# A change to a kernel

A Trainium2 kernel in Tile. Each change is traced through the code before it is run; then its result is given, and at the end why.

## The inputs

From the reference program:

~~~python
kernel_name = 'mk_conv_attn_hybrid_d2_conv_nhwc96_b0d37e'
~~~

The reference program's inputs, by name, type and shape:

~~~text
x: float32 [4, 64, 64, 96]
L0_conv_ln_gamma: float32 [96]
L0_conv_ln_beta: float32 [96]
L0_conv_W_in: float32 [96, 4896]
L0_conv_b_in: float32 [4896]
L0_conv_W_out: float32 [96, 96]
L0_conv_b_out: float32 [96]
L1_attn_Wqkv: float32 [96, 288]
L1_attn_bqkv: float32 [288]
L1_attn_Wff: float32 [96, 96]
L1_attn_bff: float32 [96]
L1_ffn_W1: float32 [384, 96]
L1_ffn_b1: float32 [384]
L1_ffn_W2: float32 [96, 384]
L1_ffn_b2: float32 [96]
~~~

## The kernel

This version passes the check below. Parts that the changes do not touch are left out, as marked.

~~~python
from contextlib import ExitStack
import concourse.bass as bass
import concourse.tile as tile
from concourse import mybir
from concourse.masks import make_identity
from concourse._compat import with_exitstack
F32 = mybir.dt.float32
F32R = mybir.dt.float32r
F16 = mybir.dt.float16
F8 = mybir.dt.float8e5
AF = mybir.ActivationFunctionType
ALU = mybir.AluOpType
AX = mybir.AxisListType
P = 128
B, H, W, C = 4, 64, 64, 96
# ... lines 16 to 22 left out
NCG = C // 32
NSH = S // 4
NT = NCG * NSH
# ... lines 26 to 57 left out
):
# ... lines 59 to 61 left out
    const = ctx.enter_context(tc.tile_pool(name="const", bufs=1))
    big = ctx.enter_context(tc.tile_pool(name="big", bufs=2))
    work = ctx.enter_context(tc.tile_pool(name="work", bufs=2))
    small = ctx.enter_context(tc.tile_pool(name="small", bufs=4))
    psum = ctx.enter_context(tc.tile_pool(name="psum", bufs=1, space=PSUM))
# ... lines 67 to 75 left out
        return psum.tile(shape, F32, tag=tag, name=name, bufs=BANKS[tag])
# ... lines 77 to 89 left out
    def load_x(b, i):
        t = xt[b, i] = sb("x", [P, J, C], F32, f"x_{b}_{i}")
        nc.sync.dma_start(t, x_v[b, i])
    def load_gx(b, i):
        t = gxt[b, i] = sb("gx", [P, J, C], F32, f"gx_{b}_{i}")
# ... lines 95 to 98 left out
    def load_raw(tag, c0, n):
        t = sb(tag, [P, n], F32, f"raw{c0}")
        nc.sync.dma_start(t[0:C, :], w_in[:, c0 : c0 + n])
        nc.sync.dma_start(t[C:P, :], w_in[64:C, c0 : c0 + n])
        return t
    raw0 = load_raw("cha", 0, A0)
    raws = [load_raw("chb", c0, C * S) for c0 in (B0, A0, C0)]
# ... lines 106 to 108 left out
    brow = sb("bu", [3 * NCG, 32 * S], F32, "brow")
    for k, c0 in enumerate((B0, A0, C0)):
        nc.scalar.dma_start(
            brow[k * NCG : (k + 1) * NCG, :],
            b_in[c0 : c0 + C * S].rearrange("(g n) -> g n", g=NCG),
        )
    brow2 = sb("bu", [2 * NCG, 32], F32, "brow2")
    for k, c0 in enumerate((2 * C, 0)):
        nc.scalar.dma_start(
            brow2[k * NCG : (k + 1) * NCG, :],
            b_in[c0 : c0 + C].rearrange("(g n) -> g n", g=NCG),
        )
    gam = const.tile([C, 1], F32, name="gam")
    nc.scalar.dma_start(gam, ln_gamma.unsqueeze(1))
    bet = const.tile([C, 1], F32, name="bet")
    nc.scalar.dma_start(bet, ln_beta.unsqueeze(1))
    b_dug = const.tile([C, 3], F32, name="b_dug")
    for k in range(3):
        nc.scalar.dma_start(b_dug[:, k : k + 1], b_in[k * C : (k + 1) * C].unsqueeze(1))
    ident = const.tile([P, P], F32, name="ident")
    make_identity(nc, ident)
    ones = const.tile([P, P], F32, name="ones")
    nc.gpsimd.memset(ones, 1.0)
    def blocks(name, heads, width, value):
        t = const.tile([C, heads, width], F32, name=name)
        nc.gpsimd.memset(t, value)
        nc.gpsimd.affine_select(
            out=t, in_=t, compare_op=ALU.is_ge, fill=0.0, base=0,
            pattern=[[-width, heads], [0, width]], channel_multiplier=1,
        )
        nc.gpsimd.affine_select(
            out=t, in_=t, compare_op=ALU.is_ge, fill=0.0, base=width - 1,
            pattern=[[width, heads], [0, width]], channel_multiplier=-1,
        )
        return t.rearrange("p h d -> p (h d)")
    third = blocks("third", G, GR, 1.0 / GR)
    mhalf = const.tile([P, J], F32, name="mhalf")
    nc.gpsimd.memset(mhalf, -0.5)
    fold = const.tile([P, 32], F32, name="fold")
    nc.gpsimd.tensor_tensor(fold, ident[:, 0:32], ident[:, 32:64], ALU.add)
    nc.gpsimd.tensor_tensor(fold, fold, ident[:, 64:96], ALU.add)
    nc.gpsimd.tensor_tensor(fold, fold, ident[:, 96:128], ALU.add)
    hmask = blocks("hmask", HEADS, D, D ** -0.5)
    yg = const.tile([CA, TC], F32, name="yg")
    nc.gpsimd.memset(yg[C:CA, :], 1.0)
    xa_t, xal_t = [], []
    for r in range(2):
        t = const.tile([P, J, CA], F32, tag=f"xa{r}", name=f"xa{r}")
        nc.gpsimd.memset(t[:, :, C:CA], 1.0)
        xa_t.append(t)
        t = const.tile([CA, J, P], F32, tag=f"xal{r}", name=f"xal{r}")
        nc.gpsimd.memset(t[C:CA], 1.0)
        xal_t.append(t)
    w_o = const.tile([CA, C], F32, name="w_o")
    w_qkv = const.tile([CA, 3 * C], F32, name="w_qkv")
    w_ff = const.tile([C, C], F32, name="w_ff")
    w_qt = const.tile([CA, CA], F32, name="w_qt")
    kvff = const.tile([CA, C], F32, name="kvff")
    w1_q = const.tile([C, HID], F8, name="w1_q")
    w2_q = const.tile([P, NK, C], F8, name="w2_q")
    b1_q = const.tile([P, NK], F32, name="b1_q")
    b2_q = const.tile([P, C], F32, name="b2_q")
    w1_sb = sb("hq", [P, NK, C], F32, "w1_sb")
    w2_sb = sb("xn2", [C, HID], F32, "w2_sb")
    b1_sb = sb("hr", [NK, P], F32, "b1_sb")
    b2_sb = sb("y16", [P, C], F32, "b2_sb")
    nc.gpsimd.memset(w_qt[C:CA, :], 0.0)
    nc.gpsimd.memset(w_qt[C:CA, C:CA], 1.0)
    def load_late():
        nc.sync.dma_start(w_o[0:C, :], w_out)
        nc.sync.dma_start(w_o[C:CA, :], b_out.unsqueeze(0))
        nc.sync.dma_start(w_qkv[0:C, :], wqkv)
        nc.sync.dma_start(w_qkv[C:CA, :], bqkv.unsqueeze(0))
        nc.sync.dma_start(w_ff, wff)
        nc.sync.dma_start(kvff[C:CA, :], bff.unsqueeze(0))
        nc.sync.dma_start(w1_sb, w1.rearrange("(m p) k -> p m k", p=P))
        nc.sync.dma_start(w2_sb, w2)
        nc.sync.dma_start(b1_sb, b1.rearrange("(m p) -> m p", p=P))
        nc.sync.dma_start(b2_sb, b2.partition_broadcast(P))
    def split_low(dst, src, engine):
        engine.tensor_tensor(dst[:, 1], src, dst[:, 0].bitcast(F32), ALU.subtract)
    def split_copies(hi, lo, mixed):
        nc.sync.dma_start(mixed[0:64].bitcast(F32), hi[0:64].bitcast(F32))
        nc.sync.dma_start(mixed[64:P].bitcast(F32), lo[0:64].bitcast(F32))
    def project(ps, wt, split):
        xs, xl = split
        for n, mv in enumerate((xs, xs, xl)):
            nc.tensor.matmul(ps, lhsT=wt[:, n], rhs=mv, start=(n == 0), stop=(n == 2))
    w_dug = const.tile([P, 3, 3 * C], F32R, name="w_dug")
    w_bac = [const.tile([P, 3, NCG, NSH * P], F32R, name=f"w_{k}") for k in range(3)]
    b_bac = const.tile([P, NSH, 3, NCG], F32, name="b_bac")
    b_rep = const.tile([P, 2, NCG], F32, name="b_rep")
    w_rep = sb("rep", [P, 3, 2 * NCG, P], F32R, "w_rep")
    def cols(k, sh):
        return (
            w_bac[k][:, :, :, sh * P : (sh + 1) * P].rearrange("k n g (s c) -> k n g s c", s=4),
            raws[k].rearrange("k (g c s) -> k g s c", g=NCG, s=S)[:, :, sh * 4 : (sh + 1) * 4],
        )
    def high_dug():
# ... lines 208 to 221 stand in the diff
    def low(k, sh, engine):
        split_low(*cols(k, sh), engine)
    bias_v = {}
    def bias_rows():
        row = bias_v[0] = sb("bu", [3 * NCG, NSH * P], F32, "bias")
        nc.vector.tensor_copy(
            row.rearrange("g (s c) -> g s c", s=S), brow.rearrange("g (c s) -> g s c", s=S)
        )
        row = bias_v[1] = sb("bu", [2 * NCG, P], F32, "bias2")
        nc.vector.tensor_copy(
            row.rearrange("g (q c) -> g q c", q=4),
            brow2.unsqueeze(1).to_broadcast([2 * NCG, 4, 32]),
        )
    def bias_turn():
        ps = bias_v[2] = bank("M", [P, NSH + 1, 3 * NCG], "bias_ps")
        for sh in range(NSH):
            nc.tensor.transpose(
                ps[:, sh, :], bias_v[0][:, sh * P : (sh + 1) * P], ident[: 3 * NCG, : 3 * NCG]
            )
        nc.tensor.transpose(ps[:, NSH, 0 : 2 * NCG], bias_v[1], ident[: 2 * NCG, : 2 * NCG])
    def bias_out():
        ps = bias_v[2]
        nc.vector.tensor_copy(b_bac.rearrange("p h k g -> p h (k g)"), ps[:, 0:NSH])
        nc.vector.tensor_copy(b_rep.rearrange("p k g -> p (k g)"), ps[:, NSH, 0 : 2 * NCG])
    def weights_attention():
        ps = bank("M", [C, CA], "wq_ps")
        nc.tensor.transpose(ps, w_qkv[:, 0:C], ident[:CA, :CA])
        nc.vector.tensor_copy(w_qt[0:C, :], ps)
    def weights_ffn1():
        ps = bank("M", [C, HID], "w1_ps")
        for m in range(NK):
            nc.tensor.transpose(ps[:, m * P : (m + 1) * P], w1_sb[:, m, :], ident)
        nc.vector.tensor_copy(w1_q, ps, saturate=False)
    def weights_ffn2():
        ps = bank("M", [P, NK, C], "w2_ps")
        for m in range(NK):
            nc.tensor.transpose(ps[:, m, :], w2_sb[:, m * P : (m + 1) * P], ident[:C, :C])
        nc.vector.tensor_copy(w2_q, ps, saturate=False)
    def weights_bias():
        ps = bank("M", [P, NK], "b1_ps")
        nc.tensor.transpose(ps, b1_sb, ident[:NK, :NK])
        b1_8 = small.tile([P, NK], F8, tag="b1_8", name="b1_8", bufs=1)
        nc.vector.tensor_copy(b1_8, ps, saturate=False)
        nc.vector.tensor_copy(b1_q, b1_8)
        b2_8 = small.tile([P, C], F8, tag="b2_8", name="b2_8", bufs=1)
        nc.vector.tensor_copy(b2_8, b2_sb, saturate=False)
# ... lines 268 to 274 stand in the diff
            for j in range(J):
                nc.vector.bn_stats(st[:, j, :], src[:, j, :])
            for j in range(J):
                nc.vector.bn_aggr(self.mv[:, j, :], st[:, j, :])
        def rstd(self, shift=True):
            self.r = small.tile([P, J], F32, tag="rstd", name=f"rstd_{self.nm}")
            nc.gpsimd.tensor_scalar(self.r, self.mv[:, :, 1], self.eps, None, ALU.add)
            self.root()
            if not shift:
                return
            self.nmr = small.tile([P, J], F32, tag="nmr", name=f"nmr_{self.nm}")
            nc.gpsimd.tensor_scalar(self.nmr, self.mv[:, :, 0], -1.0, None, ALU.mult)
            nc.gpsimd.tensor_tensor(self.nmr, self.nmr, self.r, ALU.mult)
        def offset(self):
            self.r = small.tile([P, J], F32, tag="rstd", name=f"rstd_{self.nm}")
            nc.vector.tensor_scalar(self.r, self.mv[:, :, 1], self.eps, None, ALU.add)
        def root(self):
            nc.gpsimd.tensor_tensor(self.r, self.r, mhalf, ALU.pow)
        def apply(self, dst, src):
            for j in range(J):
                nc.scalar.activation(
                    dst[:, j, 0:C], src[:, j, :], AF.Identity,
                    bias=self.nmr[:, j : j + 1], scale=self.r[:, j : j + 1],
                )
        def apply_vector(self, dst, src):
            for j in range(J):
                nc.vector.tensor_scalar(
                    dst[:, j, 0:C], src[:, j, :], self.mv[:, j, 0:1], self.r[:, j : j + 1],
                    ALU.subtract, ALU.mult,
                )
    class Plan:
        HOP = 0.15
        LOOK = 0.3
        def __init__(self, rings, free=None):
            self.rings, self.jobs = rings, []
            self.taken = {r: [] for r in rings}
            self.time = dict(free or {})
            self.rank = 0
        def job(self, engine, cost, fn, *args, after=(), take=(), free=(), late=0.0):
            j = dict(
                engine=engine, cost=cost, fn=fn, args=args, take=take, free=free, late=late,
                after=[a for a in after if a], tail=None, end=None, rank=self.rank,
            )
            self.jobs.append(j)
            return j
        def hold(self, buffer):
            self.taken[buffer.split(":")[0]].append(buffer)
        def run(self, fill=None):
            for j in self.jobs:
                j["next"] = []
            for j in self.jobs:
                for a in j["after"]:
                    a["next"].append(j)
            def tail(j):
                if j["tail"] is None:
                    j["tail"] = j["cost"] + j["late"] + max(
                        (self.HOP + tail(n) for n in j["next"]), default=0.0
                    )
                return j["tail"]
            taken, back = self.taken, {}
            todo = list(self.jobs)
            while todo:
                best = None
                for n, j in enumerate(todo):
                    if any(a["end"] is None for a in j["after"]):
                        continue
                    t = self.time.get(j["engine"], 0.0)
                    for a in j["after"]:
                        hop = 0.0 if a["engine"] == j["engine"] else self.HOP
                        t = max(t, a["end"] + a["late"] + hop)
                    full = False
                    for b in j["take"]:
                        r = b.split(":")[0]
                        if len(taken[r]) >= self.rings[r]:
                            k = taken[r][-self.rings[r]]
                            full = full or k not in back
                            t = max(t, back.get(k, 0.0) + self.HOP)
                    if full:
                        continue
                    key = (t, j["rank"], -tail(j), n)
                    if best is None or t < best[0][0] - self.LOOK or (
                        t < best[0][0] + self.LOOK and key[1:] < best[0][1:]
                    ):
                        best = key, j
                (t, _, _, n), j = best
# ... lines 360 to 366 stand in the diff
                print("%6.2f %5.2f %-6s %s %s"%(t, j["cost"], e, getattr(j["fn"],"__name__","?")+str(j["args"][:1] if j["args"] and isinstance(j["args"][0],int) else ""), j["rank"]))
                for b in j["take"]:
                    taken[b.split(":")[0]].append(b)
                for b in j["free"]:
                    back[b] = j["end"] + j["late"]
    steps = {}
    def at(step, fn, *args):
        steps.setdefault(step, []).append((fn, args))
    gn = {}
    class GroupNorm:
        def __init__(self, b):
            self.b, self.turned = b, {}
            self.mv = small.tile([C, 2], F32, tag="gmv", name=f"gmv_{b}", bufs=2)
        def transpose(self, n, tag, name):
            self.ps = bank(tag, [C, TC], f"{name}_ps_{self.b}_{n}")
            for j in range(J):
                nc.tensor.transpose(
                    self.ps[:, j * P : (j + 1) * P], gxt[self.b, n][:, j, :], ident
                )
        def turn(self, n, tag):
            self.transpose(n, tag, "gx")
            self.turned[n] = self.ps
        def stats(self, n):
            if n == 0:
                self.st = small.tile([C, NCH, 6], F32, tag="gst", name="gst_0", bufs=1)
            nc.vector.bn_stats(self.st[:, n, :], self.turned[n])
        def aggregate(self):
            nc.vector.bn_aggr(self.mv, self.st)
        def first(self):
            self.transpose(0, "M", "gc")
            t = small.tile([C, 1], F32, tag="gc", name=f"gc_{self.b}", bufs=2)
            nc.scalar.activation(self.ps, self.ps, AF.Copy, accum_out=t)
            self.c = small.tile([C, 1], F32, tag="gmc", name=f"gmc_{self.b}", bufs=2)
            nc.scalar.activation(self.c, t, AF.Copy, scale=-1.0 / TC)
            self.s = small.tile([C, 2, NCH], F32, tag="gsq", name=f"gsq_{self.b}", bufs=2)
        def sums(self, n):
            self.transpose(n, "M", "gx")
            for k, fn in enumerate((AF.Identity, AF.Square)):
                nc.scalar.activation(
                    self.ps, self.ps, fn, bias=self.c if k == 0 else 0.0,
                    accum_out=self.s[:, k, n : n + 1],
                )
        def moments(self):
            t = small.tile([C, 2], F32, tag="gt", name=f"gt_{self.b}", bufs=2)
            nc.vector.tensor_reduce(t, self.s, AX.X, ALU.add)
            nc.vector.tensor_scalar_mul(t, t, 1.0 / L)
            nc.gpsimd.tensor_tensor(self.mv[:, 0:1], t[:, 0:1], self.c, ALU.subtract)
            nc.gpsimd.tensor_tensor(t[:, 0:1], t[:, 0:1], t[:, 0:1], ALU.mult)
            nc.gpsimd.tensor_tensor(self.mv[:, 1:2], t[:, 1:2], t[:, 0:1], ALU.subtract)
        def mean(self):
            ps = bank("M", [C, 2], f"gm_ps_{self.b}")
            nc.tensor.matmul(ps[:, 0:1], lhsT=third, rhs=self.mv[:, 0:1], start=True, stop=True)
            self.m = small.tile([C, 2], F32, tag="gm", name=f"gm_{self.b}", bufs=2)
            nc.vector.tensor_copy(self.m[:, 0:1], ps[:, 0:1])
            w = small.tile([C, 1], F32, tag="gw", name=f"gw_{self.b}", bufs=2)
            nc.vector.tensor_tensor(w, self.mv[:, 0:1], ps[:, 0:1], ALU.subtract)
            engine = nc.gpsimd if self.b else nc.vector
            engine.tensor_tensor(w, w, w, ALU.mult)
            engine.tensor_tensor(w, w, self.mv[:, 1:2], ALU.add)
            self.w = w
        def root(self):
            ps = bank("M", [C, 2], f"gv_ps_{self.b}")
            nc.tensor.matmul(ps[:, 0:1], lhsT=third, rhs=self.w, start=True, stop=True)
            v = small.tile([C, 1], F32, tag="gv", name=f"gv_{self.b}", bufs=2)
            nc.vector.tensor_scalar(v, ps[:, 0:1], 1e-5, None, ALU.add)
            nc.gpsimd.tensor_tensor(self.m[:, 1:2], v, mhalf[0:C, 0:1], ALU.pow)
        def diagonal(self, k0=0, k1=2):
            if k0 == 0:
                self.dg = small.tile([C, 2, C], F32, tag="gdg", name=f"gdg_{self.b}", bufs=1)
            for k in range(k0, k1):
                nc.scalar.activation(
                    self.dg[:, k, :], ident[0:C, 0:C], AF.Copy, scale=self.m[:, k : k + 1]
                )
        def spread(self, k0=0, k1=2):
            ps = self.spread_ps = bank("M", [P, k1 - k0, C], f"gmr{k0}_ps_{self.b}")
            nc.tensor.matmul(
                ps.rearrange("p k c -> p (k c)"), lhsT=ones[0:C, :],
                rhs=self.dg[:, k0:k1].rearrange("p k c -> p (k c)"), start=True, stop=True,
            )
        def spread_out(self, k0=0, k1=2):
            if k0 == 0:
                t = self.t = small.tile([P, 2, C], F32, tag="gmr", name=f"gmr_{self.b}", bufs=2)
                gn[self.b] = [t[:, k, :].unsqueeze(1).to_broadcast([P, J, C]) for k in range(2)]
            nc.scalar.copy(self.t[:, k0:k1, :], self.spread_ps)
    def group_norm(b, s0):
        q = {}
        def make():
            q["g"] = GroupNorm(b)
            q["g"].first()
        def call(name, *args):
            getattr(q["g"], name)(*args)
# ... lines 458 to 471 left out
    class Front:
        def __init__(self, b, i):
            self.b, self.i, self.nm = b, i, f"{b}_{i}"
            self.ln = LayerNorm(1e-3, f"c_{self.nm}")
            self.wd = {}
        def centre(self, engine):
# ... lines 478 to 481 left out
        def stats(self):
            self.ln.stats(self.t)
        def apply(self):
            self.ln.apply(self.t, self.t)
# ... lines 486 to 491 left out
        def upper(self):
            self.xs = sb("xs", [P, TC], F32R, f"xs_{self.nm}")
            nc.scalar.copy(self.xs[0:C, :], self.ps)
        def low(self):
# ... lines 496 to 502 left out
        def proj(self, k):
            self.ps = bank("M", [C, TC], f"dug{k}_ps_{self.nm}")
            project(self.ps, w_dug[:, :, k * C : (k + 1) * C], split[self.b, self.i])
        def d_out(self):
            self.dd = sb("dd", [C, 2, TC], F32, f"dd_{self.nm}")
            nc.scalar.activation(self.dd[:, 0], self.ps, AF.Identity, bias=b_dug[:, 2:3])
            rep[self.b, self.i] = sb("rep", [P, 2, NCG, TC], F32, f"rep_{self.nm}")
# ... lines 510 to 513 left out
        def low_in_place(self, n):
# ... lines 515 to 517 left out
            dst, c0, c1 = ((xs[C:P], 64, C), (xl[0:64], 0, 64), (xl[64:P], 0, 64))[n]
            nc.vector.tensor_tensor(dst, self.ps[c0:c1], xs[c0:c1].bitcast(F32), ALU.subtract)
        def wide(self, k, cg):
            ps = self.wd[k, cg] = bank("M", [P, TC], f"wide{k}{cg}_ps")
            project(ps, w_rep[:, :, k * NCG + cg], split[self.b, self.i])
        def wide_d(self, cg):
            if cg == 0:
                rep[self.b, self.i] = sb("rep", [P, 2, NCG, TC], F32, f"rep_{self.nm}")
            nc.scalar.activation(
                rep[self.b, self.i][:, 0, cg], self.wd[0, cg], AF.Identity,
                bias=b_rep[:, 0, cg : cg + 1],
            )
        def wide_du(self, cg):
            t = rep[self.b, self.i]
            nc.vector.scalar_tensor_tensor(
                t[:, 1, cg], self.wd[1, cg], b_rep[:, 1, cg : cg + 1], t[:, 0, cg],
# ... lines 534 to 548 left out
    def front(b, i, s0, f=None):
        s = s0 + FRONT
        if f is None:
# ... lines 552 to 554 left out
            at(s, f.centre, nc.gpsimd)
            at(s + 1, f.scale, nc.gpsimd)
            at(s + 2, f.stats)
            at(s + 3, f.ln.rstd)
# ... lines 559 to 562 left out
            at(s + 9, f.low)
# ... lines 564 to 573 left out
    class Tile:
        def __init__(self, k):
            self.k = k
            self.g, self.r = divmod(k, NT)
            self.sh, self.cg = divmod(self.r, NCG)
            self.b, self.i = divmod(self.g, NCH)
            self.nm = f"{self.b}_{self.i}_{self.sh}_{self.cg}"
            self.cols = slice(self.sh * P, (self.sh + 1) * P)
            self.on_pool = self.r in ON_POOL
        def proj(self, tag, wt):
            ps = bank(tag, [P, TC], f"{tag}ps_{self.nm}")
            project(ps, wt[:, :, self.cg, self.cols], split[self.b, self.i])
            return ps
        def bias(self, k):
            return b_bac[:, self.sh, k, self.cg : self.cg + 1]
# ... lines 589 to 593 left out
        def b_mul(self):
            nc.gpsimd.tensor_tensor(
                self.bu, self.bu, rep[self.b, self.i][:, 1, self.cg], ALU.mult
# ... lines 597 to 599 left out
        def a_mul(self):
            nc.vector.scalar_tensor_tensor(
                self.a_ps, self.a_ps, self.bias(1), rep[self.b, self.i][:, 0, self.cg],
                ALU.add, ALU.mult,
            )
        def scan(self):
            self.h = sb("h", [P, TC], F32, f"h_{self.nm}")
            nc.vector.tensor_tensor_scan(
                self.h, self.a_ps, self.bu,
                0.0 if self.i == 0 else state[self.sh, self.cg], ALU.mult, ALU.add,
            )
        def keep(self):
            if self.i < NCH - 1:
                st = small.tile(
                    [P, 1], F32, tag=f"state{self.sh}{self.cg}", name=f"state_{self.nm}", bufs=2
                )
                nc.scalar.copy(st, self.h[:, TC - 1 : TC])
                state[self.sh, self.cg] = st
        def c_proj(self):
            self.c_ps = self.proj("CD"[self.k % 2], w_bac[2])
        def slot(self):
            if (self.g, self.sh) not in chs:
                chs[self.g, self.sh] = sb(
                    "chb" if self.sh else "cha", [P, NCG, TC], F32, f"ch_{self.nm}"
                )
            return chs[self.g, self.sh][:, self.cg, :]
        def c_mul(self):
            nc.vector.scalar_tensor_tensor(
                self.slot(), self.c_ps, self.bias(2), self.h, ALU.add, ALU.mult
            )
        def c_copy(self):
            self.ch = self.slot()
            nc.scalar.activation(self.ch, self.c_ps, AF.Identity, bias=self.bias(2))
# ... lines 633 to 635 left out
    def gather(g, sh):
        nc.gpsimd.dma_start(chs[g, 0], chs.pop((g, sh)), accum_op=ALU.add)
    def state_sum(g, last=None, first=None):
        if not first:
            y_ps[g] = bank("M" if last is None else "B", [C, TC], f"y_ps_{g}")
        t = chs.pop((g, last or 0))
        for cg in range(NCG):
            nc.tensor.matmul(
                y_ps[g][cg * 32 : (cg + 1) * 32, :], lhsT=fold, rhs=t[:, cg, :],
                start=not first, stop=(last is None or last == NSH - 1),
                tile_position=(0, 32 * cg), skip_group_check=True,
# ... lines 647 to 650 left out
    end = Plan(
        {"A": 2, "B": 1, "C": 1, "M": 3, "xal": 2, "xat": 1, "bu": 5, "h": 3, "rep": 2,
         "xs": 2, "xl": 2, "z": 2, "mv": 4},
        {"ACT": 0.5, "DVE": 2.5, "POOL": 1.5},
    )
    end.last = {}
    def tail(b, i, s0):
        nm, g = f"{b}_{i}", b * NCH + i
        v, ln = {}, LayerNorm(1e-5, f"a_{nm}")
# ... lines 660 to 674 left out
        def keep():
            v["xat"] = sb("xat", [C, J, P], F32, f"xat_{nm}")
            nc.scalar.copy(v["xat"], v["ps"])
# ... lines 678 to 686 left out
        def gram_out():
# ... lines 688 to 692 left out
            nc.scalar.copy(v["add"], v["gram"])
# ... lines 694 to 697 left out
        plan = [
            (5, state_sum, g), (6, gated), (7, project_out), (8, residual), (8, ln.stats, t),
            (9, ln.rstd), (12, ln.apply, xa, t), (14, transpose), (15, keep), (16, spill),
            (21, gram), (22, gram_out),
        ]
        if i:
            plan.append((23, gram_add))
        for n, fn, *args in plan:
            if s0 + n < K:
                at(s0 + n, fn, *args)
        if s0 + plan[-1][0] < K:
            return
        end.rank = 0
        job, a = end.job, None
        if s0 == K:
            for sh, late in ((0, 0.0), (2, 0.0), (3, 2.4)):
                w = job(f"wait{sh}", late, lambda: None)
                a = job("PE", 0.5, state_sum, g, sh, sh > 0, after=[a, w],
                        take=["B:y"] if sh == 0 else [])
# ... lines 717 to 719 left out
            a = job("DVE", 1.1, ln.stats, t, after=[a], take=[f"mv:a{i}"])
            a = job("POOL", 1.3, ln.rstd, False, after=[a])
        else:
            job("wait", 0.0, lambda: None, take=[f"mv:a{i}"])
        if s0 == K:
            applied = job("DVE", 1.3, ln.apply_vector, xa, t, after=[a], free=[f"mv:a{i}"])
        else:
            applied = job("ACT", 1.55, ln.apply, xa, t, free=[f"mv:a{i}"])
        a = job("PE", 0.4, gram, after=[applied, end.last.get("gram")], take=[f"B:g{i}"])
# ... lines 729 to 733 left out
    def attn_matrix(b, s0):
        v = {}
        def mm(shape, nm, lhsT, rhs):
            v["ps"] = bank("B" if phase["end"] else "M", shape, f"{nm}_ps_{b}")
            nc.tensor.matmul(v["ps"], lhsT=lhsT(), rhs=rhs(), start=True, stop=True)
# ... lines 739 to 755 left out
        end.rank, a = 0, end.last.get("gram")
        for n, (args, out) in enumerate(chain):
            if s0 < K:
                at(s0 + 24 + n, mm, *args)
                at(s0 + 24 + n, out)
            else:
                a = end.job("PE", 0.3, mm, *args, after=[a], take=[f"B:r{n}"])
                a = end.last["r"] = end.job("DVE", 0.25, out, after=[a], free=[f"B:r{n}"])
    def ffn(b, i, s0):
        nm = f"{b}_{i}"
        v, ln = {}, LayerNorm(1e-5, f"f_{nm}")
        t = xt[b, i]
        def tile_of(tag, drain_tag, shape, dtype, name):
            return sb(drain_tag if phase["end"] else tag, shape, dtype, f"{name}_{nm}")
# ... lines 770 to 780 left out
        def apply():
            v["xn"] = tile_of("xn2", "bu", [P, J, C], F32, "xn2")
            (ln.apply_vector if b == B - 1 else ln.apply)(v["xn"], t)
# ... lines 784 to 790 left out
        def hidden(m):
            v["h", m] = bank("M", [P, TC], f"h_ps{m}_{nm}")
# ... lines 793 to 795 left out
        def relu(m):
            if m == 0:
                v["hq"] = sb("hq", [P, NK, TC], F8, f"hq_{nm}")
            h16 = sb("h16", [P, TC], F16, f"h16_{m}_{nm}")
            nc.scalar.copy(h16, v["h", m])
            hr = sb("hr", [P, TC], F16, f"hr_{m}_{nm}")
            nc.scalar.activation(hr, h16, AF.Relu, bias=b1_q[:, m : m + 1])
            nc.scalar.activation(v["hq"][:, m, :], hr, AF.Copy, saturate=False)
        def round_hidden(m):
            if m == 0:
                v["h16"] = sb("rep", [P, NK, TC], F16, f"h16_{nm}")
            nc.scalar.copy(v["h16"][:, m, :], v["h", m])
        def relu_vector(m):
            h = v["h16"][:, m, :]
            nc.vector.tensor_scalar(h, h, b1_q[:, m : m + 1], 0.0, ALU.add, ALU.max)
        def quant():
            v["hq"] = sb("bu", [P, NK, TC], F8, f"hq_{nm}")
            nc.scalar.activation(v["hq"], v["h16"], AF.Copy, saturate=False)
        def project_out():
            ps = v["ps"] = bank("A" if phase["end"] else "M", [P, J, C], f"y2_ps_{nm}")
            for j in range(J):
                for m in range(NK):
                    nc.tensor.matmul(
                        ps[:, j, :], lhsT=v["hq"][:, m, j * P : (j + 1) * P], rhs=w2_q[:, m, :],
                        start=(m == 0), stop=(m == NK - 1),
                    )
        def round_out():
            v["y16"] = tile_of("y16", "xs", [P, J, C], F16, "y16")
            if phase["end"] and i % 2:
                nc.vector.tensor_copy(v["y16"], v["ps"])
            else:
                nc.scalar.copy(v["y16"], v["ps"])
        def bias_out():
            v["yb"] = tile_of("yb", "xl", [P, J, C], F16, "yb")
            nc.gpsimd.tensor_tensor(
                v["yb"], v["y16"], b2_q.unsqueeze(1).to_broadcast([P, J, C]), ALU.add
            )
        def total():
            v["o"] = tile_of("o", "z", [P, J, C], F32, "o")
            nc.gpsimd.tensor_tensor(v["o"], t, v["yb"], ALU.add)
        def store():
            nc.sync.dma_start(out_v[b, i], v["o"])
        plan = [
            (min(-4, K - 4 - s0) if b < B - 1 else 0, fetch),
            (0, attention), (1, residual), (1, ln.stats, t), (2, ln.rstd),
            (5, apply), (7, transpose), (8, quant_in),
            (9, hidden, 0), (10, relu, 0), (11, hidden, 1), (12, relu, 1),
            (13, hidden, 2), (14, relu, 2), (15, project_out), (16, round_out),
            (17, bias_out), (18, total), (19, store),
        ]
        done = [fn for n, fn, *args in plan if s0 + n < K]
        for n, fn, *args in plan:
            if s0 + n < K:
                at(s0 + n, fn, *args)
        if store in done:
            return
        end.rank = 1 + b * NCH + i
        assert relu not in done
        if fetch in done and attention not in done:
            end.hold(f"xal:{nm}")
        def job(engine, cost, fn, *args, **kw):
            if fn not in done:
                return end.job(engine, cost, fn, *args, **kw)
            return None
        a = job("SP", 0.5, fetch, after=[end.last.get((b, i))], late=2.5, take=[f"xal:{nm}"])
        a = job("PE", 0.46, attention, after=[a, b == B - 1 and end.last["r"]], take=[f"A:a{nm}"],
                free=[f"xal:{nm}"])
        a = job("DVE", 0.57, residual, after=[a], free=[f"A:a{nm}"])
        a = job("DVE", 1.1, ln.stats, t, after=[a], take=[f"mv:{nm}"])
        vector = b == B - 1
        a = job("POOL", 1.3 if vector else 1.8, ln.rstd, not vector, after=[a])
        a = job("DVE" if vector else "ACT", 1.3 if vector else 1.55, apply, after=[a], take=[f"bu:x{nm}"], free=[f"mv:{nm}"])
        a = job("PE", 0.45, transpose, after=[a], take=[f"C:{nm}"], free=[f"bu:x{nm}"])
        a = job("ACT", 0.6, quant_in, after=[a], take=[f"h:{nm}"], free=[f"C:{nm}"] if a else [])
        r, h, c = [], None, None
        for m in range(NK):
            h = job("PE", 0.24, hidden, m, after=[a, h], take=[f"M:{m}{nm}"], free=[f"h:{nm}"] if m == 2 else [])
            c = job("ACT", 0.57, round_hidden, m, after=[h, c], take=[f"rep:{nm}"] if m == 0 else [],
                    free=[f"M:{m}{nm}"])
            r.append(job("DVE", 0.3, relu_vector, m, after=[c]))
        a = job("ACT", 1.5, quant, after=r, take=[f"bu:q{nm}"], free=[f"rep:{nm}"])
        a = job("PE", 0.5, project_out, after=[a], take=[f"A:y{nm}"], free=[f"bu:q{nm}"])
        a = job(*(("DVE", 0.56) if i % 2 else ("ACT", 0.48)), round_out, after=[a], take=[f"xs:{nm}"], free=[f"A:y{nm}"])
        a = job("POOL", 0.95, bias_out, after=[a], take=[f"xl:{nm}"], free=[f"xs:{nm}"])
        a = job("POOL", 0.92, total, after=[a], take=[f"z:{nm}"], free=[f"xl:{nm}"])
        job("SP", 0.5, store, after=[a], late=2.5, free=[f"z:{nm}"])
    START = 6
# ... lines 883 to 890 stand in the diff
            return job("PE", cost, fn, *args, after=after, take=[key])
        q, first, second = GroupNorm(0), Front(0, 0), Front(0, 1)
        x = [land(f"x{n}", 3.6 + 0.8 * n) for n in range(NCH)]
        raw = [land(f"raw{n}", t) for n, t in enumerate((15.8, 19.8, 24.0))]
        a = []
        for n in range(NCH):
            key = f"{'AM'[n % 2]}:g{n}"
            t = mm(0.5, q.turn, n, "AM"[n % 2], after=[x[n]], key=key)
            a = [job("DVE", 0.85, q.stats, n, after=[t, *a], free=[key])]
        b = job("DVE", 0.8, bias_rows, after=[x[3]])
        b = mm(0.8, bias_turn, after=[b], key="M:b")
        b = job("DVE", 0.35, bias_out, after=[b], free=["M:b"])
        a = job("DVE", 0.4, q.aggregate, after=a)
        m = job("DVE", 1.1, q.mean, after=[a])
        r = job("DVE", 0.7, q.root, after=[m], late=0.9)
        g = []
        for n, a in enumerate((m, r)):
            a = job("ACT", 0.37, q.diagonal, n, n + 1, after=[a, *g])
            a = mm(0.75, q.spread, n, n + 1, after=[a], key=f"M:s{n}")
# ... lines 910 to 931 stand in the diff
        a = job("POOL", 1.05, first.ln.root, after=[a])
        a = job("DVE", 1.3, lambda: first.ln.apply_vector(first.t, first.t), after=[a])
        a = mm(0.5, first.transpose, after=[a], key="M:x")
        a = job("ACT", 0.74, first.affine, after=[a])
        a = job("ACT", 0.58, first.upper, after=[a])
        for n in range(3):
# ... lines 938 to 943 stand in the diff
            u.append(job("DVE", 0.74, first.wide_du, cg, after=[t, d[-1]], free=[f"M:u{cg}"]))
        last = [None] * 3
# ... lines 946 to 959 stand in the diff
                c = f"{'CD'[k % 2]}:{k}"
                last[2] = t = mm(0.7, n.c_proj, after=[a, w[2, sh], last[2]], key=c)
                if n.on_pool:
                    t = job("ACT", 0.69, n.c_copy, after=[t], free=[c])
                    if k < START - 1:
                        job("POOL", 1.3, n.c_mul_pool, after=[t, s], free=[f"h:{k}"])
                else:
                    job("DVE", 0.75, n.c_mul, after=[t, s], free=[c, f"h:{k}"])
# ... lines 968 to 999 stand in the diff
            nc.tensor.matmul(
                awake[0][:, 0:P], lhsT=ident, rhs=ident, start=True, stop=True
            )
        plan.run(stay_awake)
        return second
    second = planned_start()
    for n, fn in enumerate((weights_attention, weights_ffn1, weights_ffn2, weights_bias)):
        at(NT + 8 + NT * n, fn)
    for b in range(B):
        for i in range(NCH):
            g = b * NCH + i
            s0 = g * NT
            if g:
                front(b, i, s0, second if g == 1 else None)
            for n, sh in ((7, 1), (10, 2), (13, 3)):
                if g < N - 1 or sh == 1:
                    at(s0 + n, gather, g, sh)
            at(s0 + NT, tail, b, i, s0 + NT)
            s = s0 + NCH * NT + FFN0
            at(s - 4 if b == B - 1 else min(s, K) - 4, ffn, b, i, s)
        if b + 1 < B:
            group_norm(b + 1, b * NCH * NT)
        at((b + 1) * NCH * NT, attn_matrix, b, (b + 1) * NCH * NT)
    def call(step):
        todo = steps.get(step, [])
        n = 0
        while n < len(todo):
            fn, args = todo[n]
            fn(*args)
            n += 1
    for s in range(min(steps), START):
        call(s)
    for s in range(START, K):
        if 0 <= s + 3 < K:
            tiles[s + 3] = Tile(s + 3)
            tiles[s + 3].b_proj()
            tiles[s + 3].b_copy()
        if 0 <= s + 1 < K:
            tiles[s + 1].a_proj()
        if 0 <= s < K:
            tiles[s].c_proj()
        if 0 <= s - 1 < K:
            tiles[s - 1].keep()
        if 0 <= s + 2 < K:
            tiles[s + 2].b_mul()
        if 0 <= s - 1 < K and tiles[s - 1].on_pool:
            tiles[s - 1].c_mul_pool()
        if 0 <= s < K:
            tiles[s].scan()
        if 0 <= s + 1 < K:
            tiles[s + 1].a_mul()
        if 0 <= s < K and not tiles[s].on_pool:
            tiles[s].c_mul()
        call(s)
        if 0 <= s < K and tiles[s].on_pool:
            tiles[s].c_copy()
    phase["end"] = True
    for s in sorted(steps):
        if s >= K:
            call(s)
    awake = bank("D", [P, TC], "awake")
    def stay_awake():
        nc.tensor.matmul(
            awake, lhsT=w_dug[:, 0, 0:P], rhs=w_bac[0][:, 0, 0], start=True, stop=True
        )
    end.run(stay_awake)
_INS = [
    "x", "L0_conv_ln_gamma", "L0_conv_ln_beta", "L0_conv_W_in", "L0_conv_b_in", "L0_conv_W_out",
    "L0_conv_b_out", "L1_attn_Wqkv", "L1_attn_bqkv", "L1_attn_Wff", "L1_attn_bff", "L1_ffn_W1",
    "L1_ffn_b1", "L1_ffn_W2", "L1_ffn_b2",
]
_OUTS = [((B, H, W, C), "float32")]
def kernel(**inputs):
    import numpy as _np
    import concourse.bacc as _bacc
    import concourse.tile as _tile
    from concourse import mybir as _mybir
    from concourse.bass_utils import run_bass_kernel_spmd as _run
    nc = _bacc.Bacc("TRN2", target_bir_lowering=False, num_devices=1)
    arrays, args = {}, []
    for name in _INS:
        a = _np.ascontiguousarray(inputs[name])
        arrays[f"in_{name}_dram"] = a
        args.append(nc.dram_tensor(f"in_{name}_dram", a.shape, _mybir.dt.from_np(a.dtype), kind="ExternalInput").ap())
    for i, (shape, dtype) in enumerate(_OUTS):
        dt = _mybir.dt.from_np(_np.dtype(dtype))
        args.append(nc.dram_tensor(f"out_{i}_dram", shape, dt, kind="ExternalOutput").ap())
    with _tile.TileContext(nc) as tc:
        conv_attn_hybrid_kernel(tc, *args)
# ... lines 1089 to 1091 left out
~~~

## The check

Each version is built for the chip and then run in the instruction-level simulator with its race detector on. The run must end, and the outputs must be finite and agree with the reference within bounds. A version can fail by a data race, a semaphore race, a deadlock, NaN or inf, wrong values, a read of memory that it has not written, or a refusal by the build. The simulator fills memory that was never written with NaN and refuses most reads of bytes that still belong to an earlier tile. Tile gives a tile its slot at its first write; tiles of one tag take their slots in the order in which the code first writes them, while other ready work may be reordered; a deadlock over slots is found when the kernel is built.

## Change 1, to the kernel above

~~~diff
--- before.py
+++ after.py
@@ -208,14 +208,13 @@
         nc.scalar.copy(w_dug[:, 0], raw0)
     def low_dug():
         split_low(w_dug, raw0, nc.gpsimd)
-    def repeat(n):
-        for k, c0 in enumerate((2 * C, 0)):
-            for cg in range(NCG):
-                c = c0 + cg * 32
-                nc.gpsimd.tensor_copy(
-                    w_rep[:, n, k * NCG + cg].rearrange("p (q c) -> p q c", q=4),
-                    w_dug[:, n, c : c + 32].unsqueeze(1).to_broadcast([P, 4, 32]),
-                )
+    def repeat(n, k):
+        c0 = (2 * C, 0)[k]
+        nc.scalar.copy(
+            w_rep[:, n, k * NCG : (k + 1) * NCG].rearrange("p g (q c) -> p g q c", q=4),
+            w_dug[:, n, c0 : c0 + C].rearrange("p (g c) -> p g c", g=NCG).unsqueeze(2)
+            .to_broadcast([P, NCG, 4, 32]),
+        )
     def high(k, sh):
         dst, src = cols(k, sh)
         nc.scalar.copy(dst[:, 0], src)
@@ -268,7 +267,7 @@
         nc.vector.tensor_copy(b2_q, b2_8)
     class LayerNorm:
         def __init__(self, eps, nm):
-            self.eps, self.nm = eps, nm
+            self.eps, self.nm, self.r = eps, nm, None
         def stats(self, src):
             st = small.tile([P, J, 6], F32, tag="st", name=f"st_{self.nm}")
             self.mv = small.tile([P, J, 2], F32, tag="mv", name=f"mv_{self.nm}")
@@ -360,7 +359,7 @@
                 todo.pop(n)
                 e = j["engine"]
                 if fill is not None and e == "PE":
-                    for _ in range(int(max(0.0, t - self.time.get(e, t) - 0.2) / 0.3)):
+                    for _ in range(int(max(0.0, t - self.time.get(e, t) - 0.4) / 0.4)):
                         fill()
                 j["fn"](*j["args"])
                 j["end"] = self.time[e] = t + j["cost"]
@@ -883,8 +882,9 @@
     tiles = {k: Tile(k) for k in range(START + 3)}
     def planned_start():
         plan = Plan({"A": 2, "B": 1, "C": 1, "D": 1, "M": 3, "bu": 5, "h": 3})
-        plan.LOOK = 0.3
+        plan.LOOK = 0.6
         job = plan.job
+        plan.rank = -5
         def land(what, time):
             return job(what, time, lambda: None)
         def mm(cost, fn, *args, after, key):
@@ -910,22 +910,23 @@
             g = [job("ACT", 0.25, q.spread_out, n, n + 1, after=[a], free=[f"M:s{n}"])]
             if n == 0:
                 c = job("DVE", 0.56, first.centre, nc.vector, after=g)
+        calm = land("calm", 28.0)
         hd = job("ACT", 0.43, high_dug, after=[land("raw", 11.9)])
         ld = job("POOL", 0.8, low_dug, after=[hd])
         wd = job("SP", 1.0, split_copies, w_dug[:, 0], w_dug[:, 1], w_dug[:, 2], after=[ld], late=2.2)
-        wr = [job("POOL", 2.2, repeat, n, after=[ld]) for n in range(2)]
+        wr = [job("ACT", 0.45, repeat, n, k, after=[(hd, ld)[n]]) for n in range(2) for k in range(2)]
         w = {"rep": job("SP", 1.0, split_copies, *(w_rep[:, n] for n in range(3)), after=wr, late=2.2)}
         for sh in range(NSH):
-            plan.rank = 0
+            plan.rank = 3 * sh - 3
             for k in range(3):
                 t = job("ACT", 0.83, high, k, sh, after=[raw[k]])
                 if sh < 2:
                     t = job("DVE", 0.8, low, k, sh, nc.vector, after=[t])
                 else:
-                    t = job("POOL", 1.1, low, k, sh, nc.gpsimd, after=[t])
+                    t = job("POOL", 1.3, low, k, sh, nc.gpsimd, after=[t, calm])
                 v = w_bac[k][:, :, :, sh * P : (sh + 1) * P]
                 w[k, sh] = job("SP", 1.0, split_copies, *(v[:, n] for n in range(3)), after=[t], late=2.4)
-        plan.rank = 0
+        plan.rank = -4
         a = job("DVE", 0.56, first.scale, nc.vector, after=[c, *g])
         a = job("DVE", 1.1, first.stats, after=[a])
         a = job("DVE", 0.07, first.ln.offset, after=[a])
@@ -938,6 +939,7 @@
             a = job("DVE", 0.7, first.low_in_place, n, after=[a], free=["M:x"] if n == 2 else [])
         d, u = [], []
         for cg in range(NCG):
+            plan.rank = cg - 4
             t = mm(0.7, first.wide, 0, cg, after=[a, w["rep"]], key=f"M:d{cg}")
             d.append(job("ACT", 0.69, first.wide_d, cg, after=[t, b, *d[-1:]], free=[f"M:d{cg}"]))
             t = mm(0.7, first.wide, 1, cg, after=[t], key=f"M:u{cg}")
@@ -946,14 +948,17 @@
         s, on_pool = None, {}
         for k in range(START + 3):
             n, (sh, cg) = tiles[k], divmod(k, NCG)
-            plan.rank = 0
+            plan.rank = k - 3
             last[0] = t = mm(0.7, n.b_proj, after=[a, w[0, sh], last[0]], key=f"B:{k}")
             t = job("ACT", 0.69, n.b_copy, after=[t], take=[f"bu:{k}"], free=[f"B:{k}"])
+            plan.rank = k - 2
             if k < START + 2:
                 bu = job("POOL", 1.3, n.b_mul, after=[t, u[cg]])
+            plan.rank = k - 2
             if k < START + 1:
                 last[1] = t = mm(0.7, n.a_proj, after=[a, w[1, sh], last[1]], key=f"A:{k}")
                 t = job("DVE", 0.75, n.a_mul, after=[t, d[cg]])
+            plan.rank = k
             if k < START:
                 s = job("DVE", 1.25, n.scan, after=[t, bu, s], take=[f"h:{k}"],
                         free=[f"A:{k}", f"bu:{k}"])
@@ -968,32 +973,32 @@
                 if k < START - 1:
                     job("ACT", 0.2, n.keep, after=[s])
         plan.rank = 1
-        a = job("POOL", 1.0, second.centre, nc.gpsimd, after=g)
+        a = job("POOL", 1.0, second.centre, nc.gpsimd, after=[*g, calm])
         a = job("POOL", 1.0, second.scale, nc.gpsimd, after=[a])
         a = job("DVE", 1.1, second.stats, after=[a])
         a = job("POOL", 1.8, second.ln.rstd, after=[a])
         a = job("ACT", 1.55, second.apply, after=[a])
-        plan.rank = -1
-        a = mm(0.5, second.transpose, after=[a, land("then", 38.0)], key="M:x2")
+        plan.rank = 1
+        a = mm(0.5, second.transpose, after=[a, land("then", 37.0)], key="M:x2")
         a = job("ACT", 0.74, second.affine, after=[a])
         a = job("ACT", 0.58, second.upper, after=[a])
         b = job("DVE", 0.7, second.low, after=[a], free=["M:x2"], late=2.9)
-        plan.rank = 3
+        plan.rank = 5
         a = mm(0.7, first.proj, 1, after=[u[-1], wd], key="M:gate")
         job("ACT", 0.68, first.gate_out, after=[a], free=["M:gate"])
-        plan.rank = -1
+        plan.rank = 1
         a = mm(0.7, second.proj, 2, after=[b], key="M:d2")
         a = job("ACT", 0.69, second.d_out, after=[a], free=["M:d2"])
         b = mm(0.7, second.proj, 0, after=[a], key="M:u2")
         a = job("DVE", 0.74, second.du_out, after=[a, b], free=["M:u2"])
         a = job("SP", 0.5, second.write, after=[a], late=3.4)
         job("SP", 1.8, second.read, after=[a])
-        plan.rank = 4
+        plan.rank = 6
         job("SP", 0.5, load_gx, 1, 0, after=[land("free0", 34.0)])
         job("SP", 4.0, load_late, after=[land("free1", 37.0)])
         awake = []
         def stay_awake():
-            if hasattr(tiles[1], "c_ps"):
+            if first.ln.r is None or hasattr(tiles[1], "c_ps"):
                 return
             if not awake:
                 awake.append(bank("D", [P, TC], "awake0"))
~~~

### Trace

1. The diff, hunk by hunk.
 - `repeat(n, k)`: twelve GpSimd copies become four ScalarE copies, `w_dug` to `w_rep` (tag `rep`, F32R).
 - `LayerNorm.__init__`: adds `self.r = None`.
 - `Plan.run`: the number of filler matmuls changes (0.4 and 0.4).
 - Plan head: `LOOK` 0.6, rank -5, giving a new emission order.
 - A timer `calm` (28.0). `wr` has four ACT jobs. `low` for sh 2 and 3 on POOL waits for `calm`. Ranks become `3 * sh - 3`.
 - Ranks for the first front, the wide projections and the tiles: `-4`, `cg - 4`, `k - 3`, `k - 2`, `k`.
 - Second front: `calm`, "then" at 37.0, new ranks. `stay_awake` gains a condition on `first.ln.r`. Banks M and D are concerned.

2. Shapes of the new copy. `w_rep[:, n, k * NCG : (k + 1) * NCG]` is [128, 3, 128], split into [128, 3, 4, 32]. The source for k=0 is columns 192..287 and for k=1 columns 0..95, as [128, 3, 32], then `unsqueeze(2)` and broadcast to [128, 3, 4, 32]. `w_dug` is 288 wide, so 192+96 ends exactly at 288. Destination group k*3+g, block q, column c receives column c0+32g+c. The old loop wrote `k * NCG + cg` from `c0 + cg * 32`, repeated over q: the same values.

3. Is the operand legal on ScalarE? Partition comes from dim 0, with three free dims; the source steps are 32, 0, 1. The Trainium skill gives an operand one start address and step/count pairs in a 4-D layout, so it fits, and ScalarE may read and write SBUF. The zero step is on the source only. The `high` copy already uses four dims on this engine with an F32R output. The values in `w_dug[:, 0]` and `w_dug[:, 1]` were written as F32R, so a second F32R write has nothing more to round away. The output is declared F32R, as the matmul operand was before. Closed.

4. Are the source bytes written before the copy? `after=[(hd, ld)[n]]`: n=0 reads slice 0, written by `high_dug` (hd). n=1 reads slice 1, written by `split_low` in `low_dug` (ld, itself after hd). Rows 96..127 come from `load_raw`, which fills `t[C:P, :]`, so all 128 partitions hold data. The job `w["rep"]` is after the whole list of four, so `split_copies` reads complete slices 0 and 1 and writes slice 2. `first.wide` is after `w["rep"]`. The engine change leaves each of these as a real access that Tile orders.

5. Program order is the plan's emission order, so a changed rank could emit a reader before its writer where `after` does not name that writer. Does that happen?
 - `run` skips a job while `any(a["end"] is None for a in j["after"])`, so listed pairs hold under any rank.
 - `second.proj` lists only `second.low`, not `wd`. `wd` is ready at about 11.9 + 0.43 + 0.8 plus hops, near 13.5, with rank -5; `second.transpose` waits for 37.0. A choice needs a start within 0.6 of the best, so `wd` is emitted far earlier.
 - `b_copy` reads `b_bac` without listing `bias_out`. `b_proj` is after `a`, the last `low_in_place`, and after `w[0, sh]`, which needs `raw[0]` at 15.8; the bias chain starts from x[3] at 6.0 with rank -5. It is emitted earlier.
 - c_proj, a_proj and b_proj list their weights; `b_mul` lists `u[cg]` and `a_mul` lists `d[cg]`.
 - The second front's `centre` keeps `g`, with `calm` only added.

6. Can shared Python attributes be overwritten under the new order? `first.ps` is set by `first.transpose` and read through `low_in_place`; `first.proj(1)` comes after `u[-1]`, beyond all of those. `second.ps` for proj 2 is read by `d_out` before proj 0, which is after `a`. `spread_ps` is consumed by `spread_out` before the second diagonal, which lists `*g`. Tile attributes are per tile. No overwrite.

7. Can the planner itself find no candidate? Rings, by hand:
 - M has 3. With d0, u0, d1 taken, d2 waits for d0. `wide_d(0)` needs the d0 matmul and `bias_out`, emitted long before, and frees d0; u0 then frees after d[0]. Rank `cg - 4` puts cg 0 first at equal times.
 - bu has 5. b_copy(5) waits for bu:0, freed by scan(0), which needs only tile 0's work and the wide outputs. The last, b_copy(8), waits for scan(3).
 - A has 2: a_proj(6) waits for scan(4). C and D: c_proj(2) waits for tile 0's c_mul or c_copy.
 - h has 3: scan(3) waits for tile 0's multiplication.
 All chains point to smaller k, and `last[...]` preserves the order.

8. Slot deadlock in tag `rep`: the first writes are `w_rep` (ACT copy), `rep_0_0` (wide_d), `rep_0_1` (`second.read`). The third may need `w_rep`'s slot; its readers are the six `wide` projections and the split DMAs. None of those needs anything from `second.read`, even if one were emitted after it.

9. Slot deadlock in tag `chb`, with `calm` delaying `low` for sh 2 and 3. The three raws are released only after `low(k, 3)`. Tile 3 (sh 1) calls `slot()` for `chb`, so its first write may wait for raw 0. Could `low(0, 3)` wait on tile 3? Its inputs are `raws[0]` and `high(0, 3)`, and its output is `w_bac[0]`, a const tile. It allocates no slot and reads nothing of a tile's result. A write that waits for a slot leaves that other ready work free to be issued. The slot counts of `chb` stand in lines left out, but no dependency cycle appears with three slots or more.

10. Filler matmuls: `if first.ln.r is None or hasattr(tiles[1], "c_ps")`. `first.ln.r` exists as None from the constructor, so there is no attribute error; `offset` assigns it. From then until c_proj(1), the filler writes one `awake0` tile in bank tag D. Tile 1 is the first D user (`"CD"[1 % 2]`), and its c_proj sets `c_ps`, so no filler touches `awake0` after D is passed on. Each filler is a start/stop matmul between whole jobs, not inside a group. If no filler occurs, `awake` stays empty and D is simply untouched. `ident` is written long before.

11. After the plan, the main loop at s=6 uses b_proj(9), b_mul(8), a_proj(7), keep(5). The plan ends at b_mul(7), a_mul(6), keep(4), with b_copy through 8. The loop bounds in the diff did not move, so nothing is skipped or repeated.

12. Weighing: the riskiest new access is the broadcast ScalarE copy into `w_rep`, which closes by `after=[(hd, ld)[n]]` and by the column arithmetic in step 2. The riskiest new order is `chb` against the delayed `low`, which closes because `low` depends on nothing downstream. What remains is an emission order over partly omitted slot counts. The forecast is a pass.

Verdict before the run: it passes the check (chance of passing: 85 in 100).

### Result

The version deadlocked.

~~~text
DeadlockException: Deadlock detected!
Tile ch_0_0_1_0_561 (needed by I-562, InstActivation from kernel.py::631) is waiting for a slot of tag 'chb' of pool 'work' (bufs=3); all of that tag's slots are held by raw1824_93, raw288_96, raw3360_99.
Tile Bps_0_0_2_2_600 (needed by I-601, InstMatmult from kernel.py::196) is waiting for a slot of tag 'B' of pool 'psum' (bufs=1); all of that tag's slots are held by Bps_0_0_2_1_565.
If the tiles on a line above must be live at the same time, raise bufs= for their tag or give some of them another tag.
  line 1092, in kernel: with _tile.TileContext(nc) as tc:
~~~

## Trying a fix

`ch_0_0_1_0_561` is the slice buffer that tile 3 opens through `slot()`; I-562, at line 631, is the activation in `c_copy`. All three `chb` slots belong to the `raws`, which end only after every `high` and `low`. The change gives these jobs at `sh` 3 rank 6 and holds `low` for `calm`, while the output jobs of tile 3 have rank 3. No `after` joins them, and `Plan` has no ring for `chb`, so `c_copy` can be emitted ahead of the last `raws` readers, among them `high` on its own engine. The second line is likely a consequence: `Bps_0_0_2_1_565`, tile 7, needs `b_copy` on that engine before tile 8 gets bank B. A repair must place all twelve `low` jobs before any `chb` output. Tile 4 or 5 could open the buffer too, so `c_proj` is the common place.

~~~diff
--- before.py
+++ after.py
@@ -917,4 +917,5 @@
         wr = [job("ACT", 0.45, repeat, n, k, after=[(hd, ld)[n]]) for n in range(2) for k in range(2)]
         w = {"rep": job("SP", 1.0, split_copies, *(w_rep[:, n] for n in range(3)), after=wr, late=2.2)}
+        lows = []
         for sh in range(NSH):
             plan.rank = 3 * sh - 3
@@ -925,4 +926,5 @@
                 else:
                     t = job("POOL", 1.3, low, k, sh, nc.gpsimd, after=[t, calm])
+                lows.append(t)
                 v = w_bac[k][:, :, :, sh * P : (sh + 1) * P]
                 w[k, sh] = job("SP", 1.0, split_copies, *(v[:, n] for n in range(3)), after=[t], late=2.4)
@@ -964,5 +966,7 @@
                         free=[f"A:{k}", f"bu:{k}"])
                 c = f"{'CD'[k % 2]}:{k}"
-                last[2] = t = mm(0.7, n.c_proj, after=[a, w[2, sh], last[2]], key=c)
+                last[2] = t = mm(
+                    0.7, n.c_proj, after=[a, w[2, sh], last[2], *(lows if sh else ())], key=c
+                )
                 if n.on_pool:
                     t = job("ACT", 0.69, n.c_copy, after=[t], free=[c])
~~~

Each `low` follows its `high`, so every reader of the three `raws` is now emitted before tiles 3 to 5 can call `slot()`. The lows depend only on arrivals, `high` and `calm`, so the planner gains no cycle; scans 3 to 5 need only the `h` buffers of tiles 0 to 2. The later projections shift the emission order, which could expose an unmodelled ring such as `rep` or a left-out detail, but `wide` keeps its early ranks. A pass is likely. Chance of passing: 86 in 100.

The patched version passed the check.

The run confirms that the added order ends the deadlock; it does not test the likely bank B chain apart, and the patched version was not run on a chip. It cures the fault but over-orders. "A repair must place all twelve `low` jobs" is false: the new tile needs one slot, so the readers of one of the `raws` suffice. The patch also holds projections 3 to 5, which write no `chb` tile; `c_copy` and `c_mul` are the narrower place.

## Why change 1 failed

A tile takes its slot at its first write, by the check's own statement, so the last readers of one old tile must be able to finish before a new one enters a full tag. Before the change, `low` had no `calm` and shared rank 0 with the tiles. With raw arrivals planned at 15.8, 19.8 and 24.0, the readers were probably emitted ahead of tile 3's output, though no edge guaranteed it.

On a chip. The build stops while the instructions are being ordered, so no program exists and nothing reaches a chip.

The trace in hindsight. Step 9 went wrong. It found the right tag and the delayed job, then closed with "A write that waits for a slot leaves that other ready work free to be issued." That took for granted that work emitted later on ACT and POOL would get past the blocked write, although step 5 takes the plan's emission order as the program order. It asked only whether `low(0, 3)` depends on tile 3 by data, and never compared the emission order of the two, which the printed ranks and `after` lists allow.

Step 7 checked only the planner's rings, and a candidate for every ring says nothing about a tag outside them. Step 8 closed tag `rep` with "even if one were emitted after it", which is no proof either, though the message names no `rep` tile. Step 12 repeated step 9's closure. The column arithmetic of step 2 and the order in step 4 hold.

To carry over. When a change delays or lowers the rank of the last reader of a tile, compare its emission place with the first write of the next tile of that tag. If a hand-written planner does not list the tag among its rings, secure that order, for example by an `after` edge or by a ring for the tag, because absence of a data dependency does not exclude a slot deadlock.
